# A change to a kernel

A Trainium2 kernel in Tile for eight cores. Each change is traced through the code before it is run; then its result is given, and at the end why.

## The inputs

From the reference program:

~~~python
kernel_name = 'mk_cond_seq_d2_seqx_r4_63f1ce'
~~~

The reference program's inputs, by name, type and shape, before any split over the cores:

~~~text
x: bfloat16 [64, 64, 256]
cond_256: bfloat16 [64, 64]
L0_cond_attn_gamma_w: bfloat16 [256, 64]
L0_cond_attn_beta_w: bfloat16 [256, 64]
L0_cond_W_q: bfloat16 [256, 256]
L0_cond_W_k: bfloat16 [256, 256]
L0_cond_W_v: bfloat16 [256, 256]
L0_cond_W_o: bfloat16 [256, 256]
L0_cond_attn_alpha_w: bfloat16 [256, 64]
L0_cond_ffn_gamma_w: bfloat16 [256, 64]
L0_cond_ffn_beta_w: bfloat16 [256, 64]
L0_cond_gate_w: bfloat16 [1024, 256]
L0_cond_hidden_w: bfloat16 [1024, 256]
L0_cond_out_w: bfloat16 [256, 1024]
L0_cond_out_b: bfloat16 [256]
L0_cond_ffn_alpha_w: bfloat16 [256, 64]
L1_cond_weight: bfloat16 [256]
L1_cond_bias: bfloat16 [256]
L1_cond_lin_w: bfloat16 [256, 64]
L1_cond_lin_b: bfloat16 [256]
~~~

## The kernel

This version passes the check below.

~~~python
import numpy as np
import ml_dtypes
import concourse.bass as bass
from concourse import mybir
BF = mybir.dt.bfloat16
F32 = mybir.dt.float32
ALU = mybir.AluOpType
ACTF = mybir.ActivationFunctionType
AX = mybir.AxisListType
ALL = ("core_a", "core_b", "hbm")
def input_shard_spec():
    return {"x": (ALL, None, None), "cond_256": (ALL, None)}
def kernel(tc, ins, outs):
    nc = tc.nc
    out = outs[0]
    pe, dve, act, pool, sp = nc.tensor, nc.vector, nc.scalar, nc.gpsimd, nc.sync
    tab = np.zeros((128, 160), np.float32)
    tab[:, :128] = np.eye(128)
    for p in range(128):
        tab[p, 128 + (p // 64) * 16:128 + (p // 64) * 16 + 16] = 1.0
    tab_d = nc.inline_tensor(tab.astype(ml_dtypes.bfloat16), name="ctab")
    e8 = np.zeros((8, 512), np.float32)
    for b in range(8):
        e8[b, b * 64:(b + 1) * 64] = 1.0
    e8_d = nc.inline_tensor(e8.astype(ml_dtypes.bfloat16), name="ce8")
    msk = np.zeros((128, 2), np.float32)
    for p in range(128):
        msk[p, (p // 16) % 2] = 1.0
    msk_d = nc.inline_tensor(msk, name="cmsk")
    def bc(ap, shape):
        return ap.to_broadcast(shape)
    with (
        tc.sbuf_pool(name="w", bufs=1) as W,
        tc.sbuf_pool(name="act", bufs=1) as A,
        tc.sbuf_pool(name="tmp", bufs=2) as T,
        tc.psum_pool(name="ps", bufs=4) as PM,
        tc.psum_pool(name="pss", bufs=4) as PSS,
    ):
        x_sb = A.tile([128, 4, 256], BF, name="x_sb")
        sp.dma_start(out=x_sb[:], in_=ins["x"][:, :, :].rearrange("b l d -> (b l) d").rearrange("(t p) d -> p t d", p=128))
        cst = W.tile([128, 160], BF, name="cst")
        act.dma_start(out=cst[:], in_=tab_d[:, :])
        ident = cst[:, 0:128]
        onesbd = cst[:, 128:160]
        E8 = W.tile([8, 512], BF, name="E8")
        act.dma_start(out=E8[:], in_=e8_d[:, :])
        mk = W.tile([128, 2], F32, name="mk")
        act.dma_start(out=mk[:], in_=msk_d[:, :])
        cond = W.tile([8, 64], BF, name="cond")
        act.dma_start(out=cond[:], in_=ins["cond_256"][:, :])
        wc = W.tile([128, 2, 8, 64], BF, name="wc")
        names = ["L0_cond_attn_gamma_w", "L0_cond_attn_alpha_w", "L0_cond_ffn_gamma_w", "L0_cond_ffn_alpha_w",
                 "L0_cond_attn_beta_w", "L0_cond_ffn_beta_w", "L1_cond_lin_w"]
        for i, n in enumerate(names):
            (sp if i % 2 else act).dma_start(out=wc[:, :, i, :], in_=ins[n][:, :].rearrange("(c p) t -> p c t", p=128))
        wnat = {}
        for n in ["L0_cond_W_q", "L0_cond_W_k", "L0_cond_W_v", "L0_cond_W_o"]:
            wnat[n] = W.tile([128, 2, 256], BF, name=n)
            sp.dma_start(out=wnat[n][:], in_=ins[n][:, :].rearrange("(c p) d -> p c d", p=128))
        gate_n = W.tile([128, 8, 256], BF, name="gate_n")
        sp.dma_start(out=gate_n[:], in_=ins["L0_cond_gate_w"][:, :].rearrange("(c p) d -> p c d", p=128))
        hid_n = W.tile([128, 8, 256], BF, name="hid_n")
        act.dma_start(out=hid_n[:], in_=ins["L0_cond_hidden_w"][:, :].rearrange("(c p) d -> p c d", p=128))
        ow_n = W.tile([128, 2, 1024], BF, name="ow_n")
        sp.dma_start(out=ow_n[:], in_=ins["L0_cond_out_w"][:, :].rearrange("(c p) d -> p c d", p=128))
        rows = W.tile([1, 2, 256], BF, name="rows")
        act.dma_start(out=rows[:, 0, :], in_=ins["L0_cond_out_b"][None, :])
        act.dma_start(out=rows[:, 1, :], in_=ins["L1_cond_lin_b"][None, :])
        wb = W.tile([128, 2, 256], BF, name="wb")
        pool.dma_start(out=wb[:, 0, :], in_=ins["L1_cond_weight"][:].partition_broadcast(128))
        pool.dma_start(out=wb[:, 1, :], in_=ins["L1_cond_bias"][:].partition_broadcast(128))
        one1 = W.tile([1, 128], BF, name="one1")
        pool.memset(one1[:], 1.0)
        nhalf = W.tile([128, 4], F32, name="nhalf")
        pool.memset(nhalf[:], -0.5)
        vbd = A.tile([128, 8, 8, 2, 16], BF, name="vbd")
        pool.memset(vbd[:], 0.0)
        cp = [0]
        def evac(o, i):
            cp[0] += 1
            if cp[0] % 2:
                dve.tensor_copy(out=o, in_=i)
            else:
                act.copy(out=o, in_=i)
        cond2 = W.tile([8, 2, 64], BF, name="cond2")
        for h in range(2):
            dve.tensor_copy(out=cond2[:, h, :], in_=cond[:])
        p = PM.tile([128, 512], F32, tag="mm", name="p_t")
        pe.matmul(p[:], lhsT=cond2[:].rearrange("p a b -> p (a b)"), rhs=E8[:], start=True, stop=True)
        tT = W.tile([128, 512], BF, name="tT")
        dve.tensor_copy(out=tT[:], in_=p[:])
        p = PM.tile([128, 4, 256], BF, tag="mm", name="p_wc")
        for pr in range(4):
            for c in range(2):
                if pr < 3:
                    pe.transpose(p[:, pr, c * 128:(c + 1) * 128], wc[:, c, 2 * pr:2 * pr + 2, :].rearrange("p a b -> p (a b)"), ident)
                else:
                    pe.transpose(p[0:64, pr, c * 128:(c + 1) * 128], wc[:, c, 6, :], ident)
        wcT = W.tile([128, 4, 256], BF, name="wcT")
        dve.tensor_copy(out=wcT[:, 0:3, :], in_=p[:, 0:3, :])
        dve.tensor_copy(out=wcT[0:64, 3, :], in_=p[0:64, 3, :])
        def cw(i):
            h = i % 2
            return wcT[h * 64:(h + 1) * 64, i // 2, :], tT[h * 64:(h + 1) * 64, :]
        nat = {}
        for key, i in (("g1", 0), ("a1", 1), ("g2", 2), ("a2", 3)):
            w_, t_ = cw(i)
            nat[key] = A.tile([128, 4, 256], BF, name="nat_" + key)
            for h in range(2):
                p = PM.tile([128, 2, 256], F32, tag="mm", name="p_nat")
                for j in range(2):
                    t = 2 * h + j
                    pe.matmul(p[:, j, :], lhsT=t_[:, t * 128:(t + 1) * 128], rhs=w_, start=True, stop=True)
                evac(nat[key][:, 2 * h:2 * h + 2, :], p[:])
        W2 = W.tile([128, 256], BF, name="W2")
        pool.tensor_tensor(out=W2[:], in0=wb[:, 0, :], in1=wb[:, 0, :], op=ALU.mult)
        B2 = A.tile([128, 4, 256], F32, name="B2")
        w_, t_ = cw(6)
        tar = A.tile([128, 4, 256], F32, name="tar")
        for h in range(2):
            p = PM.tile([128, 2, 256], F32, tag="mm", name="p_tar")
            for j in range(2):
                t = 2 * h + j
                pe.matmul(p[:, j, :], lhsT=t_[:, t * 128:(t + 1) * 128], rhs=w_, start=True, stop=False)
                pe.matmul(p[:, j, :], lhsT=one1[:], rhs=rows[:, 1, :], start=False, stop=True)
            act.activation(out=tar[:, 2 * h:2 * h + 2, :], in_=p[:], func=ACTF.Tanh)
        for t in range(4):
            pool.tensor_tensor(out=tar[:, t, :], in0=tar[:, t, :], in1=wb[:, 1, :], op=ALU.add)
            pool.tensor_tensor(out=tar[:, t, :], in0=tar[:, t, :], in1=wb[:, 0, :], op=ALU.mult)
            pool.tensor_tensor(out=B2[:, t, :], in0=tar[:, t, :], in1=wb[:, 1, :], op=ALU.add)
        def transpose_w(dst, src_blocks):
            n = len(src_blocks)
            for s in range(0, n, 8):
                m = min(8, n - s)
                p = PM.tile([128, 1024], BF, tag="mm", name="p_wt")
                for j in range(m):
                    pe.transpose(p[:, j * 128:(j + 1) * 128], src_blocks[s + j], ident)
                evac(dst[:, s * 128:(s + m) * 128], p[:, :m * 128])
        wT = {}
        for n in ["L0_cond_W_q", "L0_cond_W_k", "L0_cond_W_v"]:
            wT[n] = W.tile([128, 2, 256], BF, name=n + "T")
            transpose_w(wT[n][:].rearrange("p a b -> p (a b)"),
                        [wnat[n][:, oc, kc * 128:(kc + 1) * 128] for kc in range(2) for oc in range(2)])
        woT = W.tile([128, 2, 256], BF, name="woT")
        wop = W.tile([128, 2, 2, 4, 2, 16], BF, name="wop")
        for oc in range(2):
            for c in range(2):
                pool.tensor_copy(out=wop[:, oc, :, :, c, :],
                                 in_=wnat["L0_cond_W_o"][:, oc, c * 128:(c + 1) * 128].rearrange("p (r h d) -> p h r d", r=4, h=2, d=16))
        transpose_w(woT[:].rearrange("p a b -> p (a b)"),
                    [wop[:, oc, h2].rearrange("p r c d -> p (r c d)") for h2 in range(2) for oc in range(2)])
        gT = W.tile([128, 2, 1024], BF, name="gT")
        transpose_w(gT[:].rearrange("p a b -> p (a b)"),
                    [gate_n[:, oc, kc * 128:(kc + 1) * 128] for kc in range(2) for oc in range(8)])
        uT = W.tile([128, 2, 1024], BF, name="uT")
        transpose_w(uT[:].rearrange("p a b -> p (a b)"),
                    [hid_n[:, oc, kc * 128:(kc + 1) * 128] for kc in range(2) for oc in range(8)])
        owT = W.tile([128, 8, 256], BF, name="owT")
        transpose_w(owT[:].rearrange("p a b -> p (a b)"),
                    [ow_n[:, oc, kc * 128:(kc + 1) * 128] for kc in range(8) for oc in range(2)])
        def rstd_of(ss, n, inv, eps, key):
            ms = T.tile([128, n], F32, tag="ms" + key, name="ms")
            dve.tensor_scalar(out=ms[:], in0=ss, scalar1=inv, scalar2=eps, op0=ALU.mult, op1=ALU.add)
            r = T.tile([128, n], F32, tag="r" + key, name="r")
            pool.tensor_tensor(out=r[:], in0=ms[:], in1=nhalf[:, :n], op=ALU.pow)
            return r
        def ada_norm(src, tiles, gkey, bi, dst, key):
            n = len(tiles)
            ss = T.tile([128, n], F32, tag="ss" + key, name="ss")
            for j, t in enumerate(tiles):
                sq = T.tile([128, 256], BF, tag="sq" + key, name="sq")
                act.activation(out=sq[:], in_=src(t), func=ACTF.Square, accum_out=ss[:, j:j + 1])
            r = rstd_of(ss[:], n, 1.0 / 256, 1e-6, key)
            hn = T.tile([128, n, 256], BF, tag="hn" + key, name="hn")
            w_, t_ = cw(bi)
            p = PM.tile([128, 2, n * 128], F32, tag="mm", name="p_hT")
            for j, t in enumerate(tiles):
                dve.scalar_tensor_tensor(out=hn[:, j, :], in0=src(t), scalar=r[:, j:j + 1], in1=nat[gkey][:, t, :],
                                         op0=ALU.mult, op1=ALU.mult)
                for c in range(2):
                    o = p[:, c, j * 128:(j + 1) * 128]
                    pe.matmul(o, lhsT=hn[:, j, c * 128:(c + 1) * 128], rhs=ident, start=True, stop=False)
                    pe.matmul(o, lhsT=w_[:, c * 128:(c + 1) * 128], rhs=t_[:, t * 128:(t + 1) * 128], start=False, stop=True)
            evac(dst, p[:])
        h1T = A.tile([128, 2, 512], BF, name="h1T")
        x1 = A.tile([128, 4, 256], F32, name="x1")
        h2T = A.tile([128, 2, 512], BF, name="h2T")
        actT = A.tile([128, 8, 512], BF, name="actT")
        res = A.tile([128, 4, 256], BF, name="res")
        def attention(hf):
            tiles = [2 * hf, 2 * hf + 1]
            tok = slice(hf * 256, hf * 256 + 256)
            ada_norm(lambda t: x_sb[:, t, :], tiles, "g1", 4, h1T[:, :, tok], "a")
            qb = T.tile([128, 2, 4, 2, 64], BF, tag="qb", name="qb")
            kT = T.tile([128, 2, 4, 64], BF, tag="kT", name="kT")
            p = PM.tile([128, 2, 4, 64], F32, tag="mm", name="p_q")
            for c in range(2):
                for kc in range(2):
                    pe.matmul(p[:, c], lhsT=wT["L0_cond_W_q"][:, kc, c * 128:(c + 1) * 128], rhs=h1T[:, kc, tok],
                              start=kc == 0, stop=kc == 1)
            for h2 in range(2):
                if h2 == 0:
                    dve.tensor_scalar(out=qb[:, :, :, h2, :], in0=p[:], scalar1=mk[:, h2:h2 + 1], scalar2=None, op0=ALU.mult)
                else:
                    act.activation(out=qb[:, :, :, h2, :], in_=p[:], func=ACTF.Copy, scale=mk[:, h2:h2 + 1])
            p = PM.tile([128, 2, 4, 64], F32, tag="mm", name="p_k")
            for c in range(2):
                for kc in range(2):
                    pe.matmul(p[:, c], lhsT=wT["L0_cond_W_k"][:, kc, c * 128:(c + 1) * 128], rhs=h1T[:, kc, tok],
                              start=kc == 0, stop=kc == 1)
            evac(kT[:], p[:])
            p = PM.tile([128, 4, 128], F32, tag="mm", name="p_v")
            for j in range(4):
                b = hf * 4 + j
                for kc in range(2):
                    for c in range(2):
                        pe.matmul(p[c * 64:(c + 1) * 64, j, :], lhsT=h1T[:, kc, b * 64:(b + 1) * 64],
                                  rhs=wT["L0_cond_W_v"][:, kc, c * 128:(c + 1) * 128], start=kc == 0, stop=kc == 1,
                                  skip_group_check=True)
            for c in range(2):
                evac(vbd[c * 64:(c + 1) * 64, hf * 4:hf * 4 + 4, :, c, :],
                     p[c * 64:(c + 1) * 64].rearrange("p b (h d) -> p b h d", d=16))
            S = [PSS.tile([128, 4, 2, 64], F32, tag="s", name="S") for r in range(4)]
            for b in range(4):
                for c in range(2):
                    for r in range(4):
                        ps_ = slice(32 * r, 32 * r + 32)
                        pe.matmul(S[r][:, b, c, :], lhsT=qb[ps_, c, b].rearrange("p a b -> p (a b)"), rhs=kT[ps_, c, b, :],
                                  start=(b == 0 and c == 0), stop=False, tile_position=(32 * r, 0), skip_group_check=True)
            negM = T.tile([128, 4, 8], BF, tag="negM", name="negM")
            P = T.tile([128, 4, 4, 128], BF, tag="P", name="P")
            PT = T.tile([128, 4, 4, 128], BF, tag="PT", name="PT")
            for r in range(4):
                dve.tensor_reduce(out=negM[:, r, :], in_=S[r][:].rearrange("p b c k -> p (b c) k"), axis=AX.X, op=ALU.max, negate=True)
                pe.matmul(S[r][:].rearrange("p b c k -> p (b c) k"), lhsT=ident, rhs=negM[:, r, :, None].to_broadcast([128, 8, 64]),
                          start=False, stop=True, skip_group_check=True)
                act.activation(out=P[:, r], in_=S[r][:].rearrange("p b c k -> p b (c k)"), func=ACTF.Exp, scale=0.25)
            for rp in range(2):
                p = PM.tile([128, 2, 4, 128], BF, tag="mm", name="p_pt")
                for j in range(2):
                    for b in range(4):
                        pe.transpose(p[:, j, b, :], P[:, 2 * rp + j, b, :], ident)
                evac(PT[:, 2 * rp:2 * rp + 2], p[:])
            pO = PM.tile([128, 2, 4, 64], F32, tag="mm", name="p_o")
            pL = PM.tile([128, 4, 2, 64], F32, tag="mm", name="p_l")
            for b in range(4):
                for h2 in range(2):
                    for r in range(4):
                        pe.matmul(pO[32 * r:32 * r + 32, h2, b, :],
                                  lhsT=vbd[:, hf * 4 + b, 2 * r + h2].rearrange("p c d -> p (c d)"),
                                  rhs=PT[:, r, b, h2 * 64:(h2 + 1) * 64], start=True, stop=True, skip_group_check=True)
            for r in range(4):
                pe.matmul(pL[32 * r:32 * r + 32].rearrange("p a b c -> p (a b c)"), lhsT=onesbd,
                          rhs=PT[:, r].rearrange("p a b -> p (a b)"), start=True, stop=True, skip_group_check=True)
            R = T.tile([128, 4, 2, 64], F32, tag="R", name="R")
            dve.reciprocal(out=R[:], in_=pL[:])
            OT = T.tile([128, 2, 4, 64], BF, tag="OT", name="OT")
            dve.tensor_tensor(out=OT[:], in0=pO[:], in1=R[:].rearrange("p b h q -> p h b q"), op=ALU.mult)
            p = PM.tile([128, 2, 256], F32, tag="mm", name="p_wo")
            for j in range(2):
                for h2 in range(2):
                    pe.matmul(p[:, j, :], lhsT=OT[:, h2, 2 * j:2 * j + 2, :].rearrange("p a b -> p (a b)"), rhs=woT[:, h2, :],
                              start=h2 == 0, stop=h2 == 1)
            tmp = T.tile([128, 2, 256], F32, tag="t1", name="t1")
            dve.tensor_tensor(out=tmp[:], in0=p[:], in1=nat["a1"][:, tiles[0]:tiles[0] + 2, :], op=ALU.mult)
            pool.tensor_tensor(out=x1[:, tiles[0]:tiles[0] + 2, :], in0=tmp[:], in1=x_sb[:, tiles[0]:tiles[0] + 2, :], op=ALU.add)
        def ffn(hf):
            tiles = [2 * hf, 2 * hf + 1]
            tok = slice(hf * 256, hf * 256 + 256)
            ada_norm(lambda t: x1[:, t, :], tiles, "g2", 5, h2T[:, :, tok], "f")
            for hp in range(4):
                pg = PM.tile([128, 2, 256], F32, tag="mm", name="p_g")
                pu = PM.tile([128, 2, 256], F32, tag="mm", name="p_u")
                for j in range(2):
                    hc = 2 * hp + j
                    for kc in range(2):
                        pe.matmul(pg[:, j, :], lhsT=gT[:, kc, hc * 128:(hc + 1) * 128], rhs=h2T[:, kc, tok], start=kc == 0, stop=kc == 1)
                    for kc in range(2):
                        pe.matmul(pu[:, j, :], lhsT=uT[:, kc, hc * 128:(hc + 1) * 128], rhs=h2T[:, kc, tok], start=kc == 0, stop=kc == 1)
                sg = T.tile([128, 2, 256], BF, tag="sg", name="sg")
                act.activation(out=sg[:], in_=pg[:], func=ACTF.Silu)
                dve.tensor_tensor(out=actT[:, 2 * hp:2 * hp + 2, tok], in0=pu[:], in1=sg[:], op=ALU.mult)
            py = PM.tile([128, 2, 256], F32, tag="mm", name="p_y")
            for j, t in enumerate(tiles):
                for hc in range(8):
                    pe.matmul(py[:, j, :], lhsT=actT[:, hc, t * 128:(t + 1) * 128], rhs=owT[:, hc, :], start=hc == 0, stop=False)
                pe.matmul(py[:, j, :], lhsT=one1[:], rhs=rows[:, 0, :], start=False, stop=True)
            tmp = T.tile([128, 2, 256], F32, tag="t2", name="t2")
            dve.tensor_tensor(out=tmp[:], in0=py[:], in1=nat["a2"][:, tiles[0]:tiles[0] + 2, :], op=ALU.mult)
            y = T.tile([128, 2, 256], F32, tag="y", name="y")
            pool.tensor_tensor(out=y[:], in0=tmp[:], in1=x1[:, tiles[0]:tiles[0] + 2, :], op=ALU.add)
            mv = T.tile([128, 2, 2], F32, tag="mv", name="mv")
            for j in range(2):
                st = T.tile([128, 6], F32, tag="st", name="st")
                dve.bn_stats(out=st[:], in_=y[:, j, :])
                dve.bn_aggr(out=mv[:, j, :], in_=st[:])
            r = rstd_of(mv[:, :, 1], 2, 1.0, 1e-5, "l")
            for j, t in enumerate(tiles):
                n = T.tile([128, 256], F32, tag="n", name="n")
                dve.tensor_scalar(out=n[:], in0=y[:, j, :], scalar1=mv[:, j, 0:1], scalar2=r[:, j:j + 1], op0=ALU.subtract, op1=ALU.mult)
                dve.tensor_tensor(out=n[:], in0=n[:], in1=W2[:], op=ALU.mult)
                dve.tensor_tensor(out=res[:, t, :], in0=n[:], in1=B2[:, t, :], op=ALU.add)
        attention(0)
        attention(1)
        ffn(0)
        ffn(1)
        every = A.tile([128, 8, 1024], BF, name="every")
        with tc.collective(replica_groups=[list(range(8))], shared_outs=[every[:]], sems=1) as cc:
            (recv,) = cc.sems
            inc = cc.remote_dma_broadcast_einops(every[:], res[:].rearrange("p t d -> p (t d)"), remote_sem=recv, repeat="R p f -> S p R f")
            cc.wait_inc(recv, inc, acquire=[every[:]])
        of = out[:, :, :].rearrange("b l d -> (b l) d").rearrange("(r t p) d -> r p t d", r=8, p=128)
        for r in range(8):
            (sp if r % 2 else act).dma_start(out=of[r], in_=every[:, r, :].rearrange("p (t d) -> p t d", t=4))
~~~

## The check

Each version is built for the chip and then run in the instruction-level simulator with its race detector on. The run must end, and the outputs must be finite and agree with the reference within bounds. A version can fail by a data race, a semaphore race, a deadlock, NaN or inf, wrong values, a read of memory that it has not written, or a refusal by the build. The simulator fills memory that was never written with NaN and refuses most reads of bytes that still belong to an earlier tile. Tile gives a tile its slot at its first write; tiles of one tag take their slots in the order in which the code first writes them, while other ready work may be reordered; a deadlock over slots is found when the kernel is built. The race detector takes semaphore waits and drains, with what follows from them, as order. Queue order serves between TensorE's matmuls and transposes, except in the row-tile case below; on another engine it does not order a compute instruction's write after an earlier compute instruction's read, whatever the distance. It also counts as data races, when nothing orders them, two engines on one PSUM bank and 32-partition quadrant, reads included; two matmuls from different row tiles of one tiling mode into one bank and quadrant; and two Pool instructions in which different Q7 cores both read or both write the same 16 partitions, the cores being counted from each operand's start partition. A wait on an engine's compute instruction covers its earlier compute instructions. Most reads of SBUF or PSUM bytes last written under another tensor's name are refused, padding included.

## Change 1, to the kernel above

~~~diff
--- before.py
+++ after.py
@@ -14,166 +14,180 @@
     nc = tc.nc
     out = outs[0]
     pe, dve, act, pool, sp = nc.tensor, nc.vector, nc.scalar, nc.gpsimd, nc.sync
-    tab = np.zeros((128, 160), np.float32)
-    tab[:, :128] = np.eye(128)
-    for p in range(128):
-        tab[p, 128 + (p // 64) * 16:128 + (p // 64) * 16 + 16] = 1.0
-    tab_d = nc.inline_tensor(tab.astype(ml_dtypes.bfloat16), name="ctab")
-    e8 = np.zeros((8, 512), np.float32)
-    for b in range(8):
-        e8[b, b * 64:(b + 1) * 64] = 1.0
-    e8_d = nc.inline_tensor(e8.astype(ml_dtypes.bfloat16), name="ce8")
+    id_d = nc.inline_tensor(np.eye(128, dtype=np.float32).astype(ml_dtypes.bfloat16), name="cident")
     msk = np.zeros((128, 2), np.float32)
     for p in range(128):
         msk[p, (p // 16) % 2] = 1.0
     msk_d = nc.inline_tensor(msk, name="cmsk")
-    def bc(ap, shape):
-        return ap.to_broadcast(shape)
     with (
         tc.sbuf_pool(name="w", bufs=1) as W,
         tc.sbuf_pool(name="act", bufs=1) as A,
         tc.sbuf_pool(name="tmp", bufs=2) as T,
-        tc.psum_pool(name="ps", bufs=4) as PM,
         tc.psum_pool(name="pss", bufs=4) as PSS,
+        tc.psum_pool(name="psm", bufs=2) as PMM,
+        tc.psum_pool(name="psf", bufs=2) as PFL,
     ):
         x_sb = A.tile([128, 4, 256], BF, name="x_sb")
-        sp.dma_start(out=x_sb[:], in_=ins["x"][:, :, :].rearrange("b l d -> (b l) d").rearrange("(t p) d -> p t d", p=128))
-        cst = W.tile([128, 160], BF, name="cst")
-        act.dma_start(out=cst[:], in_=tab_d[:, :])
-        ident = cst[:, 0:128]
-        onesbd = cst[:, 128:160]
-        E8 = W.tile([8, 512], BF, name="E8")
-        act.dma_start(out=E8[:], in_=e8_d[:, :])
+        xv = ins["x"][:, :, :].rearrange("b l d -> (b l) d").rearrange("(t p) d -> p t d", p=128)
+        idt = W.tile([128, 128], BF, name="idt")
+        ident = idt[:, :]
+        cond2 = W.tile([8, 2, 64], BF, name="cond2")
+        wc = W.tile([128, 2, 8, 64], BF, name="wc")
         mk = W.tile([128, 2], F32, name="mk")
+        wnat = {}
+        cnames = ["L0_cond_attn_gamma_w", "L0_cond_attn_beta_w", "L0_cond_attn_alpha_w", "L0_cond_ffn_gamma_w",
+                  "L0_cond_ffn_beta_w", "L0_cond_ffn_alpha_w", "L1_cond_lin_w"]
+        def ld_c(eng, i):
+            eng.dma_start(out=wc[:, :, i, :], in_=ins[cnames[i]][:, :].rearrange("(c p) t -> p c t", p=128))
+        def ld_w(eng, n, rows_, cols):
+            wnat[n] = W.tile([128, rows_ // 128, cols], BF, name=n)
+            eng.dma_start(out=wnat[n][:], in_=ins[n][:, :].rearrange("(c p) d -> p c d", p=128))
+        act.dma_start(out=cond2[:], in_=ins["cond_256"][:, None, :].to_broadcast([8, 2, 64]))
+        sp.dma_start(out=x_sb[:, 0:2, :], in_=xv[:, 0:2, :])
+        act.dma_start(out=idt[:], in_=id_d[:, :])
+        ld_c(sp, 0)
+        ld_c(act, 1)
+        ld_w(sp, "L0_cond_W_q", 256, 256)
         act.dma_start(out=mk[:], in_=msk_d[:, :])
-        cond = W.tile([8, 64], BF, name="cond")
-        act.dma_start(out=cond[:], in_=ins["cond_256"][:, :])
-        wc = W.tile([128, 2, 8, 64], BF, name="wc")
-        names = ["L0_cond_attn_gamma_w", "L0_cond_attn_alpha_w", "L0_cond_ffn_gamma_w", "L0_cond_ffn_alpha_w",
-                 "L0_cond_attn_beta_w", "L0_cond_ffn_beta_w", "L1_cond_lin_w"]
-        for i, n in enumerate(names):
-            (sp if i % 2 else act).dma_start(out=wc[:, :, i, :], in_=ins[n][:, :].rearrange("(c p) t -> p c t", p=128))
-        wnat = {}
-        for n in ["L0_cond_W_q", "L0_cond_W_k", "L0_cond_W_v", "L0_cond_W_o"]:
-            wnat[n] = W.tile([128, 2, 256], BF, name=n)
-            sp.dma_start(out=wnat[n][:], in_=ins[n][:, :].rearrange("(c p) d -> p c d", p=128))
-        gate_n = W.tile([128, 8, 256], BF, name="gate_n")
-        sp.dma_start(out=gate_n[:], in_=ins["L0_cond_gate_w"][:, :].rearrange("(c p) d -> p c d", p=128))
-        hid_n = W.tile([128, 8, 256], BF, name="hid_n")
-        act.dma_start(out=hid_n[:], in_=ins["L0_cond_hidden_w"][:, :].rearrange("(c p) d -> p c d", p=128))
-        ow_n = W.tile([128, 2, 1024], BF, name="ow_n")
-        sp.dma_start(out=ow_n[:], in_=ins["L0_cond_out_w"][:, :].rearrange("(c p) d -> p c d", p=128))
+        ld_w(act, "L0_cond_W_k", 256, 256)
+        ld_w(sp, "L0_cond_W_v", 256, 256)
+        sp.dma_start(out=x_sb[:, 2:4, :], in_=xv[:, 2:4, :])
+        ld_c(act, 2)
+        ld_w(sp, "L0_cond_W_o", 256, 256)
+        ld_c(act, 3)
+        ld_w(sp, "L0_cond_gate_w", 1024, 256)
+        ld_c(act, 4)
+        ld_w(act, "L0_cond_hidden_w", 1024, 256)
+        ld_w(sp, "L0_cond_out_w", 256, 1024)
+        ld_c(act, 5)
+        ld_c(act, 6)
         rows = W.tile([1, 2, 256], BF, name="rows")
-        act.dma_start(out=rows[:, 0, :], in_=ins["L0_cond_out_b"][None, :])
-        act.dma_start(out=rows[:, 1, :], in_=ins["L1_cond_lin_b"][None, :])
         wb = W.tile([128, 2, 256], BF, name="wb")
+        pool.dma_start(out=rows[:, 0, :], in_=ins["L0_cond_out_b"][None, :])
+        pool.dma_start(out=rows[:, 1, :], in_=ins["L1_cond_lin_b"][None, :])
         pool.dma_start(out=wb[:, 0, :], in_=ins["L1_cond_weight"][:].partition_broadcast(128))
         pool.dma_start(out=wb[:, 1, :], in_=ins["L1_cond_bias"][:].partition_broadcast(128))
         one1 = W.tile([1, 128], BF, name="one1")
-        pool.memset(one1[:], 1.0)
         nhalf = W.tile([128, 4], F32, name="nhalf")
         pool.memset(nhalf[:], -0.5)
-        vbd = A.tile([128, 8, 8, 2, 16], BF, name="vbd")
+        epsc = W.tile([128, 2, 4], F32, name="epsc")
+        pool.memset(epsc[:, 0, :], 1e-6)
+        pool.memset(epsc[:, 1, :], 1e-5)
+        pool.memset(one1[:], 1.0)
+        vbd = A.tile([128, 8, 8, 34], BF, name="vbd")
         pool.memset(vbd[:], 0.0)
-        cp = [0]
-        def evac(o, i):
-            cp[0] += 1
-            if cp[0] % 2:
+        pool.memset(vbd[0:64, :, :, 32:33], 1.0)
+        pool.memset(vbd[64:128, :, :, 33:34], 1.0)
+        def evac(o, i, e):
+            if e == "d":
                 dve.tensor_copy(out=o, in_=i)
             else:
                 act.copy(out=o, in_=i)
-        cond2 = W.tile([8, 2, 64], BF, name="cond2")
-        for h in range(2):
-            dve.tensor_copy(out=cond2[:, h, :], in_=cond[:])
-        p = PM.tile([128, 512], F32, tag="mm", name="p_t")
-        pe.matmul(p[:], lhsT=cond2[:].rearrange("p a b -> p (a b)"), rhs=E8[:], start=True, stop=True)
+        p = PFL.tile([128, 8], F32, tag="fl", name="p_t")
+        pe.matmul(p[:], lhsT=cond2[:].rearrange("p a b -> p (a b)"), rhs=idt[0:8, 0:8], start=True, stop=True)
         tT = W.tile([128, 512], BF, name="tT")
-        dve.tensor_copy(out=tT[:], in_=p[:])
-        p = PM.tile([128, 4, 256], BF, tag="mm", name="p_wc")
-        for pr in range(4):
+        dve.tensor_copy(out=tT[:].rearrange("p (b l) -> p b l", b=8), in_=p[:, :, None].to_broadcast([128, 8, 64]))
+        wcT = W.tile([128, 4, 256], BF, name="wcT")
+        def cond_pair(pr, e):
+            p = PFL.tile([128, 256], BF, tag="fl", name="p_wc")
+            k = 128 if pr < 3 else 64
             for c in range(2):
-                if pr < 3:
-                    pe.transpose(p[:, pr, c * 128:(c + 1) * 128], wc[:, c, 2 * pr:2 * pr + 2, :].rearrange("p a b -> p (a b)"), ident)
-                else:
-                    pe.transpose(p[0:64, pr, c * 128:(c + 1) * 128], wc[:, c, 6, :], ident)
-        wcT = W.tile([128, 4, 256], BF, name="wcT")
-        dve.tensor_copy(out=wcT[:, 0:3, :], in_=p[:, 0:3, :])
-        dve.tensor_copy(out=wcT[0:64, 3, :], in_=p[0:64, 3, :])
+                pe.transpose(p[0:k, c * 128:(c + 1) * 128],
+                             wc[:, c, 2 * pr:2 * pr + k // 64, :].rearrange("p a b -> p (a b)"), ident)
+            evac(wcT[0:k, pr, :], p[0:k, :], e)
         def cw(i):
             h = i % 2
             return wcT[h * 64:(h + 1) * 64, i // 2, :], tT[h * 64:(h + 1) * 64, :]
         nat = {}
-        for key, i in (("g1", 0), ("a1", 1), ("g2", 2), ("a2", 3)):
+        def make_nat(key, i, h, e):
             w_, t_ = cw(i)
-            nat[key] = A.tile([128, 4, 256], BF, name="nat_" + key)
+            if h == 0:
+                nat[key] = A.tile([128, 4, 256], BF, name="nat_" + key)
+            p = PFL.tile([128, 2, 256], F32, tag="fl", name="p_nat")
+            for j in range(2):
+                t = 2 * h + j
+                pe.matmul(p[:, j, :], lhsT=t_[:, t * 128:(t + 1) * 128], rhs=w_, start=True, stop=True)
+            evac(nat[key][:, 2 * h:2 * h + 2, :], p[:], e)
+        def transpose_w(dst, src_blocks, engs):
+            n = len(src_blocks)
+            for k, s in enumerate(range(0, n, 8)):
+                m = min(8, n - s)
+                p = PFL.tile([128, 1024], BF, tag="fl", name="p_wt")
+                for j in range(m):
+                    pe.transpose(p[:, j * 128:(j + 1) * 128], src_blocks[s + j], ident)
+                evac(dst[:, s * 128:(s + m) * 128], p[:, :m * 128], engs[k % len(engs)])
+        wT = {}
+        def make_qkv(n, e):
+            wT[n] = W.tile([128, 2, 256], BF, name=n + "T")
+            transpose_w(wT[n][:].rearrange("p a b -> p (a b)"),
+                        [wnat[n][:, oc, kc * 128:(kc + 1) * 128] for kc in range(2) for oc in range(2)], e)
+        cond_pair(0, "d")
+        make_nat("g1", 0, 0, "d")
+        make_qkv("L0_cond_W_q", "a")
+        make_qkv("L0_cond_W_k", "d")
+        make_qkv("L0_cond_W_v", "a")
+        make_nat("g1", 0, 1, "d")
+        woT = W.tile([128, 2, 256], BF, name="woT")
+        gT = W.tile([128, 2, 1024], BF, name="gT")
+        uT = W.tile([128, 2, 1024], BF, name="uT")
+        owT = W.tile([128, 8, 256], BF, name="owT")
+        W2 = W.tile([128, 256], BF, name="W2")
+        Cb = W.tile([128, 256], F32, name="Cb")
+        B2 = A.tile([128, 4, 256], F32, name="B2")
+        tar = A.tile([128, 4, 256], F32, name="tar")
+        def setup_rest():
+            cond_pair(1, "a")
+            make_nat("a1", 2, 0, "a")
+            make_nat("a1", 2, 1, "d")
+            wop = W.tile([128, 2, 2, 4, 2, 16], BF, name="wop")
+            for oc in range(2):
+                for c in range(2):
+                    pool.tensor_copy(out=wop[:, oc, :, :, c, :],
+                                     in_=wnat["L0_cond_W_o"][:, oc, c * 128:(c + 1) * 128].rearrange("p (r h d) -> p h r d", r=4, h=2, d=16))
+            transpose_w(woT[:].rearrange("p a b -> p (a b)"),
+                        [wop[:, oc, h2].rearrange("p r c d -> p (r c d)") for h2 in range(2) for oc in range(2)], "d")
+            make_nat("g2", 3, 0, "a")
+            transpose_w(gT[:].rearrange("p a b -> p (a b)"),
+                        [wnat["L0_cond_gate_w"][:, oc, kc * 128:(kc + 1) * 128] for kc in range(2) for oc in range(8)], "da")
+            transpose_w(uT[:].rearrange("p a b -> p (a b)"),
+                        [wnat["L0_cond_hidden_w"][:, oc, kc * 128:(kc + 1) * 128] for kc in range(2) for oc in range(8)], "da")
+            cond_pair(2, "d")
+            make_nat("g2", 3, 1, "a")
+            transpose_w(owT[:].rearrange("p a b -> p (a b)"),
+                        [wnat["L0_cond_out_w"][:, oc, kc * 128:(kc + 1) * 128] for kc in range(8) for oc in range(2)], "da")
+            make_nat("a2", 5, 0, "a")
+            make_nat("a2", 5, 1, "a")
+            cond_pair(3, "d")
+            pool.tensor_tensor(out=W2[:], in0=wb[:, 0, :], in1=wb[:, 0, :], op=ALU.mult)
+            pool.tensor_tensor(out=Cb[:], in0=wb[:, 0, :], in1=wb[:, 1, :], op=ALU.mult)
+            pool.tensor_tensor(out=Cb[:], in0=Cb[:], in1=wb[:, 1, :], op=ALU.add)
+            w_, t_ = cw(6)
             for h in range(2):
-                p = PM.tile([128, 2, 256], F32, tag="mm", name="p_nat")
+                p = PFL.tile([128, 2, 256], F32, tag="fl", name="p_tar")
                 for j in range(2):
                     t = 2 * h + j
-                    pe.matmul(p[:, j, :], lhsT=t_[:, t * 128:(t + 1) * 128], rhs=w_, start=True, stop=True)
-                evac(nat[key][:, 2 * h:2 * h + 2, :], p[:])
-        W2 = W.tile([128, 256], BF, name="W2")
-        pool.tensor_tensor(out=W2[:], in0=wb[:, 0, :], in1=wb[:, 0, :], op=ALU.mult)
-        B2 = A.tile([128, 4, 256], F32, name="B2")
-        w_, t_ = cw(6)
-        tar = A.tile([128, 4, 256], F32, name="tar")
-        for h in range(2):
-            p = PM.tile([128, 2, 256], F32, tag="mm", name="p_tar")
-            for j in range(2):
-                t = 2 * h + j
-                pe.matmul(p[:, j, :], lhsT=t_[:, t * 128:(t + 1) * 128], rhs=w_, start=True, stop=False)
-                pe.matmul(p[:, j, :], lhsT=one1[:], rhs=rows[:, 1, :], start=False, stop=True)
-            act.activation(out=tar[:, 2 * h:2 * h + 2, :], in_=p[:], func=ACTF.Tanh)
-        for t in range(4):
-            pool.tensor_tensor(out=tar[:, t, :], in0=tar[:, t, :], in1=wb[:, 1, :], op=ALU.add)
-            pool.tensor_tensor(out=tar[:, t, :], in0=tar[:, t, :], in1=wb[:, 0, :], op=ALU.mult)
-            pool.tensor_tensor(out=B2[:, t, :], in0=tar[:, t, :], in1=wb[:, 1, :], op=ALU.add)
-        def transpose_w(dst, src_blocks):
-            n = len(src_blocks)
-            for s in range(0, n, 8):
-                m = min(8, n - s)
-                p = PM.tile([128, 1024], BF, tag="mm", name="p_wt")
-                for j in range(m):
-                    pe.transpose(p[:, j * 128:(j + 1) * 128], src_blocks[s + j], ident)
-                evac(dst[:, s * 128:(s + m) * 128], p[:, :m * 128])
-        wT = {}
-        for n in ["L0_cond_W_q", "L0_cond_W_k", "L0_cond_W_v"]:
-            wT[n] = W.tile([128, 2, 256], BF, name=n + "T")
-            transpose_w(wT[n][:].rearrange("p a b -> p (a b)"),
-                        [wnat[n][:, oc, kc * 128:(kc + 1) * 128] for kc in range(2) for oc in range(2)])
-        woT = W.tile([128, 2, 256], BF, name="woT")
-        wop = W.tile([128, 2, 2, 4, 2, 16], BF, name="wop")
-        for oc in range(2):
-            for c in range(2):
-                pool.tensor_copy(out=wop[:, oc, :, :, c, :],
-                                 in_=wnat["L0_cond_W_o"][:, oc, c * 128:(c + 1) * 128].rearrange("p (r h d) -> p h r d", r=4, h=2, d=16))
-        transpose_w(woT[:].rearrange("p a b -> p (a b)"),
-                    [wop[:, oc, h2].rearrange("p r c d -> p (r c d)") for h2 in range(2) for oc in range(2)])
-        gT = W.tile([128, 2, 1024], BF, name="gT")
-        transpose_w(gT[:].rearrange("p a b -> p (a b)"),
-                    [gate_n[:, oc, kc * 128:(kc + 1) * 128] for kc in range(2) for oc in range(8)])
-        uT = W.tile([128, 2, 1024], BF, name="uT")
-        transpose_w(uT[:].rearrange("p a b -> p (a b)"),
-                    [hid_n[:, oc, kc * 128:(kc + 1) * 128] for kc in range(2) for oc in range(8)])
-        owT = W.tile([128, 8, 256], BF, name="owT")
-        transpose_w(owT[:].rearrange("p a b -> p (a b)"),
-                    [ow_n[:, oc, kc * 128:(kc + 1) * 128] for kc in range(8) for oc in range(2)])
-        def rstd_of(ss, n, inv, eps, key):
-            ms = T.tile([128, n], F32, tag="ms" + key, name="ms")
-            dve.tensor_scalar(out=ms[:], in0=ss, scalar1=inv, scalar2=eps, op0=ALU.mult, op1=ALU.add)
+                    pe.matmul(p[:, j, :], lhsT=t_[:, t * 128:(t + 1) * 128], rhs=w_, start=True, stop=False)
+                    pe.matmul(p[:, j, :], lhsT=one1[:], rhs=rows[:, 1, :], start=False, stop=True)
+                act.activation(out=tar[:, 2 * h:2 * h + 2, :], in_=p[:], func=ACTF.Tanh)
+                for t in (2 * h, 2 * h + 1):
+                    pool.tensor_tensor(out=tar[:, t, :], in0=tar[:, t, :], in1=wb[:, 0, :], op=ALU.mult)
+                    pool.tensor_tensor(out=B2[:, t, :], in0=tar[:, t, :], in1=Cb[:], op=ALU.add)
+        def rstd_of(ms, n, eps, key):
             r = T.tile([128, n], F32, tag="r" + key, name="r")
-            pool.tensor_tensor(out=r[:], in0=ms[:], in1=nhalf[:, :n], op=ALU.pow)
+            me = T.tile([128, n], F32, tag="me" + key, name="me")
+            pool.tensor_tensor(out=me[:], in0=ms, in1=epsc[:, eps, :n], op=ALU.add)
+            pool.tensor_tensor(out=r[:], in0=me[:], in1=nhalf[:, :n], op=ALU.pow)
             return r
-        def ada_norm(src, tiles, gkey, bi, dst, key):
+        def ada_norm(src, tiles, gkey, bi, dst, key, e):
             n = len(tiles)
             ss = T.tile([128, n], F32, tag="ss" + key, name="ss")
             for j, t in enumerate(tiles):
                 sq = T.tile([128, 256], BF, tag="sq" + key, name="sq")
-                act.activation(out=sq[:], in_=src(t), func=ACTF.Square, accum_out=ss[:, j:j + 1])
-            r = rstd_of(ss[:], n, 1.0 / 256, 1e-6, key)
+                act.activation(out=sq[:], in_=src(t), func=ACTF.Square, scale=0.0625, accum_out=ss[:, j:j + 1])
+            r = rstd_of(ss[:], n, 0, key)
             hn = T.tile([128, n, 256], BF, tag="hn" + key, name="hn")
             w_, t_ = cw(bi)
-            p = PM.tile([128, 2, n * 128], F32, tag="mm", name="p_hT")
+            p = PMM.tile([128, 2, n * 128], F32, tag="mm", name="p_hT")
             for j, t in enumerate(tiles):
                 dve.scalar_tensor_tensor(out=hn[:, j, :], in0=src(t), scalar=r[:, j:j + 1], in1=nat[gkey][:, t, :],
                                          op0=ALU.mult, op1=ALU.mult)
@@ -181,35 +195,46 @@
                     o = p[:, c, j * 128:(j + 1) * 128]
                     pe.matmul(o, lhsT=hn[:, j, c * 128:(c + 1) * 128], rhs=ident, start=True, stop=False)
                     pe.matmul(o, lhsT=w_[:, c * 128:(c + 1) * 128], rhs=t_[:, t * 128:(t + 1) * 128], start=False, stop=True)
-            evac(dst, p[:])
+            evac(dst, p[:], e)
         h1T = A.tile([128, 2, 512], BF, name="h1T")
-        x1 = A.tile([128, 4, 256], F32, name="x1")
         h2T = A.tile([128, 2, 512], BF, name="h2T")
+        t1 = A.tile([128, 4, 256], BF, name="t1")
         actT = A.tile([128, 8, 512], BF, name="actT")
         res = A.tile([128, 4, 256], BF, name="res")
+        x1p = {}
         def attention(hf):
             tiles = [2 * hf, 2 * hf + 1]
             tok = slice(hf * 256, hf * 256 + 256)
-            ada_norm(lambda t: x_sb[:, t, :], tiles, "g1", 4, h1T[:, :, tok], "a")
+            ada_norm(lambda t: x_sb[:, t, :], tiles, "g1", 1, h1T[:, :, tok], "a", "a")
+            yield
             qb = T.tile([128, 2, 4, 2, 64], BF, tag="qb", name="qb")
             kT = T.tile([128, 2, 4, 64], BF, tag="kT", name="kT")
-            p = PM.tile([128, 2, 4, 64], F32, tag="mm", name="p_q")
+            p = PMM.tile([128, 2, 4, 64], F32, tag="mm", name="p_q")
             for c in range(2):
                 for kc in range(2):
                     pe.matmul(p[:, c], lhsT=wT["L0_cond_W_q"][:, kc, c * 128:(c + 1) * 128], rhs=h1T[:, kc, tok],
                               start=kc == 0, stop=kc == 1)
-            for h2 in range(2):
-                if h2 == 0:
-                    dve.tensor_scalar(out=qb[:, :, :, h2, :], in0=p[:], scalar1=mk[:, h2:h2 + 1], scalar2=None, op0=ALU.mult)
-                else:
-                    act.activation(out=qb[:, :, :, h2, :], in_=p[:], func=ACTF.Copy, scale=mk[:, h2:h2 + 1])
-            p = PM.tile([128, 2, 4, 64], F32, tag="mm", name="p_k")
+            dve.tensor_scalar(out=qb[:, :, :, 0, :], in0=p[:], scalar1=mk[:, 0:1], scalar2=None, op0=ALU.mult)
+            act.activation(out=qb[:, :, :, 1, :], in_=p[:], func=ACTF.Copy, scale=mk[:, 1:2])
+            p = PMM.tile([128, 2, 4, 64], F32, tag="mm", name="p_k")
             for c in range(2):
                 for kc in range(2):
                     pe.matmul(p[:, c], lhsT=wT["L0_cond_W_k"][:, kc, c * 128:(c + 1) * 128], rhs=h1T[:, kc, tok],
                               start=kc == 0, stop=kc == 1)
-            evac(kT[:], p[:])
-            p = PM.tile([128, 4, 128], F32, tag="mm", name="p_v")
+            evac(kT[:], p[:], "a")
+            yield
+            S = [PSS.tile([128, 4, 2, 64], F32, tag="s", name="S") for r in range(4)]
+            for b in range(4):
+                for c in range(2):
+                    for r in range(4):
+                        ps_ = slice(32 * r, 32 * r + 32)
+                        pe.matmul(S[r][:, b, c, :], lhsT=qb[ps_, c, b].rearrange("p a b -> p (a b)"), rhs=kT[ps_, c, b, :],
+                                  start=True, stop=True, tile_position=(32 * r, 0), skip_group_check=True)
+            negM = T.tile([128, 4, 4, 2], BF, tag="negM", name="negM")
+            PT = T.tile([128, 4, 4, 128], BF, tag="PT", name="PT")
+            for r in range(4):
+                dve.tensor_reduce(out=negM[:, r], in_=S[r][:], axis=AX.X, op=ALU.max, negate=True)
+            p = PMM.tile([128, 4, 128], F32, tag="mm", name="p_v")
             for j in range(4):
                 b = hf * 4 + j
                 for kc in range(2):
@@ -218,59 +243,63 @@
                                   rhs=wT["L0_cond_W_v"][:, kc, c * 128:(c + 1) * 128], start=kc == 0, stop=kc == 1,
                                   skip_group_check=True)
             for c in range(2):
-                evac(vbd[c * 64:(c + 1) * 64, hf * 4:hf * 4 + 4, :, c, :],
-                     p[c * 64:(c + 1) * 64].rearrange("p b (h d) -> p b h d", d=16))
-            S = [PSS.tile([128, 4, 2, 64], F32, tag="s", name="S") for r in range(4)]
-            for b in range(4):
-                for c in range(2):
+                evac(vbd[c * 64:(c + 1) * 64, hf * 4:hf * 4 + 4, :, c * 16:(c + 1) * 16],
+                     p[c * 64:(c + 1) * 64].rearrange("p b (h d) -> p b h d", d=16), "a")
+            yield
+            for r in range(4):
+                ST = PSS.tile([128, 4, 128], F32, tag="s", name="ST")
+                ps_ = slice(32 * r, 32 * r + 32)
+                for b in range(4):
+                    for c in range(2):
+                        pe.matmul(ST[c * 64:(c + 1) * 64, b, :], lhsT=kT[ps_, c, b, :],
+                                  rhs=qb[ps_, c, b].rearrange("p a b -> p (a b)"),
+                                  start=b == 0, stop=False, tile_position=(32 * r, 64 * c), skip_group_check=True)
+                for b in range(4):
+                    for c in range(2):
+                        pe.matmul(ST[c * 64:(c + 1) * 64, b, :], lhsT=negM[:, r, b, c:c + 1].to_broadcast([128, 64]),
+                                  rhs=ident, start=False, stop=b == 3, tile_position=(0, 64 * c), skip_group_check=True)
+                act.activation(out=PT[:, r], in_=ST[:], func=ACTF.Exp, scale=0.25)
+            yield
+            OT = T.tile([128, 2, 4, 64], BF, tag="OT", name="OT")
+            pT = PMM.tile([128, 4, 128], BF, tag="mm", name="p_ot")
+            for j in range(2):
+                pO = PMM.tile([128, 2, 4, 34], F32, tag="mm", name="p_o")
+                for bb in range(2):
+                    b = 2 * j + bb
                     for r in range(4):
-                        ps_ = slice(32 * r, 32 * r + 32)
-                        pe.matmul(S[r][:, b, c, :], lhsT=qb[ps_, c, b].rearrange("p a b -> p (a b)"), rhs=kT[ps_, c, b, :],
-                                  start=(b == 0 and c == 0), stop=False, tile_position=(32 * r, 0), skip_group_check=True)
-            negM = T.tile([128, 4, 8], BF, tag="negM", name="negM")
-            P = T.tile([128, 4, 4, 128], BF, tag="P", name="P")
-            PT = T.tile([128, 4, 4, 128], BF, tag="PT", name="PT")
-            for r in range(4):
-                dve.tensor_reduce(out=negM[:, r, :], in_=S[r][:].rearrange("p b c k -> p (b c) k"), axis=AX.X, op=ALU.max, negate=True)
-                pe.matmul(S[r][:].rearrange("p b c k -> p (b c) k"), lhsT=ident, rhs=negM[:, r, :, None].to_broadcast([128, 8, 64]),
-                          start=False, stop=True, skip_group_check=True)
-                act.activation(out=P[:, r], in_=S[r][:].rearrange("p b c k -> p b (c k)"), func=ACTF.Exp, scale=0.25)
-            for rp in range(2):
-                p = PM.tile([128, 2, 4, 128], BF, tag="mm", name="p_pt")
-                for j in range(2):
-                    for b in range(4):
-                        pe.transpose(p[:, j, b, :], P[:, 2 * rp + j, b, :], ident)
-                evac(PT[:, 2 * rp:2 * rp + 2], p[:])
-            pO = PM.tile([128, 2, 4, 64], F32, tag="mm", name="p_o")
-            pL = PM.tile([128, 4, 2, 64], F32, tag="mm", name="p_l")
-            for b in range(4):
-                for h2 in range(2):
-                    for r in range(4):
-                        pe.matmul(pO[32 * r:32 * r + 32, h2, b, :],
-                                  lhsT=vbd[:, hf * 4 + b, 2 * r + h2].rearrange("p c d -> p (c d)"),
-                                  rhs=PT[:, r, b, h2 * 64:(h2 + 1) * 64], start=True, stop=True, skip_group_check=True)
-            for r in range(4):
-                pe.matmul(pL[32 * r:32 * r + 32].rearrange("p a b c -> p (a b c)"), lhsT=onesbd,
-                          rhs=PT[:, r].rearrange("p a b -> p (a b)"), start=True, stop=True, skip_group_check=True)
-            R = T.tile([128, 4, 2, 64], F32, tag="R", name="R")
-            dve.reciprocal(out=R[:], in_=pL[:])
-            OT = T.tile([128, 2, 4, 64], BF, tag="OT", name="OT")
-            dve.tensor_tensor(out=OT[:], in0=pO[:], in1=R[:].rearrange("p b h q -> p h b q"), op=ALU.mult)
-            p = PM.tile([128, 2, 256], F32, tag="mm", name="p_wo")
+                        for h2 in range(2):
+                            pe.matmul(pO[64 * h2:64 * h2 + 64, bb, r, :], lhsT=PT[:, r, b, h2 * 64:(h2 + 1) * 64],
+                                      rhs=vbd[:, hf * 4 + b, 2 * r + h2, :], start=True, stop=True, skip_group_check=True)
+                R = T.tile([128, 2, 4, 2], F32, tag="R", name="R")
+                dve.reciprocal(out=R[:], in_=pO[:, :, :, 32:34])
+                On = T.tile([128, 2, 4, 2, 16], BF, tag="On", name="On")
+                for bb in range(2):
+                    dve.tensor_tensor(out=On[:, bb], in0=pO[:, bb, :, 0:32].rearrange("p r (c d) -> p r c d", c=2),
+                                      in1=R[:, bb, :, :, None].to_broadcast([128, 4, 2, 16]), op=ALU.mult)
+                for bb in range(2):
+                    pe.transpose(pT[:, 2 * j + bb, :], On[:, bb].rearrange("p r c d -> p (r c d)"), ident)
+            evac(OT[:], pT[:].rearrange("p b (h q) -> p h b q", h=2), "a")
+            yield
+            p = PMM.tile([128, 2, 256], F32, tag="mm", name="p_wo")
             for j in range(2):
                 for h2 in range(2):
                     pe.matmul(p[:, j, :], lhsT=OT[:, h2, 2 * j:2 * j + 2, :].rearrange("p a b -> p (a b)"), rhs=woT[:, h2, :],
                               start=h2 == 0, stop=h2 == 1)
-            tmp = T.tile([128, 2, 256], F32, tag="t1", name="t1")
-            dve.tensor_tensor(out=tmp[:], in0=p[:], in1=nat["a1"][:, tiles[0]:tiles[0] + 2, :], op=ALU.mult)
-            pool.tensor_tensor(out=x1[:, tiles[0]:tiles[0] + 2, :], in0=tmp[:], in1=x_sb[:, tiles[0]:tiles[0] + 2, :], op=ALU.add)
+            ts = slice(tiles[0], tiles[0] + 2)
+            dve.tensor_tensor(out=t1[:, ts, :], in0=p[:], in1=nat["a1"][:, ts, :], op=ALU.mult)
+            q = PMM.tile([128, 2, 256], F32, tag="mm", name="x1p")
+            pe.matmul(q[:], lhsT=ident, rhs=x_sb[:, ts, :], start=True, stop=False)
+            pe.matmul(q[:], lhsT=ident, rhs=t1[:, ts, :], start=False, stop=True)
+            x1p[hf] = q
+            yield
+            ada_norm(lambda t: x1p[hf][:, t - 2 * hf, :], tiles, "g2", 4, h2T[:, :, tok], "f", "a")
         def ffn(hf):
             tiles = [2 * hf, 2 * hf + 1]
+            ts = slice(tiles[0], tiles[0] + 2)
             tok = slice(hf * 256, hf * 256 + 256)
-            ada_norm(lambda t: x1[:, t, :], tiles, "g2", 5, h2T[:, :, tok], "f")
             for hp in range(4):
-                pg = PM.tile([128, 2, 256], F32, tag="mm", name="p_g")
-                pu = PM.tile([128, 2, 256], F32, tag="mm", name="p_u")
+                pg = PSS.tile([128, 2, 256], F32, tag="s", name="p_g")
+                pu = PSS.tile([128, 2, 256], F32, tag="s", name="p_u")
                 for j in range(2):
                     hc = 2 * hp + j
                     for kc in range(2):
@@ -280,30 +309,42 @@
                 sg = T.tile([128, 2, 256], BF, tag="sg", name="sg")
                 act.activation(out=sg[:], in_=pg[:], func=ACTF.Silu)
                 dve.tensor_tensor(out=actT[:, 2 * hp:2 * hp + 2, tok], in0=pu[:], in1=sg[:], op=ALU.mult)
-            py = PM.tile([128, 2, 256], F32, tag="mm", name="p_y")
+            yield
+            py = PFL.tile([128, 2, 256], F32, tag="fl", name="p_y")
             for j, t in enumerate(tiles):
                 for hc in range(8):
                     pe.matmul(py[:, j, :], lhsT=actT[:, hc, t * 128:(t + 1) * 128], rhs=owT[:, hc, :], start=hc == 0, stop=False)
                 pe.matmul(py[:, j, :], lhsT=one1[:], rhs=rows[:, 0, :], start=False, stop=True)
-            tmp = T.tile([128, 2, 256], F32, tag="t2", name="t2")
-            dve.tensor_tensor(out=tmp[:], in0=py[:], in1=nat["a2"][:, tiles[0]:tiles[0] + 2, :], op=ALU.mult)
-            y = T.tile([128, 2, 256], F32, tag="y", name="y")
-            pool.tensor_tensor(out=y[:], in0=tmp[:], in1=x1[:, tiles[0]:tiles[0] + 2, :], op=ALU.add)
+            t2 = T.tile([128, 2, 256], BF, tag="t2", name="t2")
+            dve.tensor_tensor(out=t2[:], in0=py[:], in1=nat["a2"][:, ts, :], op=ALU.mult)
+            y = PMM.tile([128, 2, 256], F32, tag="mm", name="p_yy")
+            pe.matmul(y[:], lhsT=ident, rhs=x_sb[:, ts, :], start=True, stop=False)
+            pe.matmul(y[:], lhsT=ident, rhs=t1[:, ts, :], start=False, stop=False)
+            pe.matmul(y[:], lhsT=ident, rhs=t2[:], start=False, stop=True)
             mv = T.tile([128, 2, 2], F32, tag="mv", name="mv")
             for j in range(2):
                 st = T.tile([128, 6], F32, tag="st", name="st")
                 dve.bn_stats(out=st[:], in_=y[:, j, :])
                 dve.bn_aggr(out=mv[:, j, :], in_=st[:])
-            r = rstd_of(mv[:, :, 1], 2, 1.0, 1e-5, "l")
+            r = rstd_of(mv[:, :, 1], 2, 1, "l")
             for j, t in enumerate(tiles):
-                n = T.tile([128, 256], F32, tag="n", name="n")
-                dve.tensor_scalar(out=n[:], in0=y[:, j, :], scalar1=mv[:, j, 0:1], scalar2=r[:, j:j + 1], op0=ALU.subtract, op1=ALU.mult)
-                dve.tensor_tensor(out=n[:], in0=n[:], in1=W2[:], op=ALU.mult)
-                dve.tensor_tensor(out=res[:, t, :], in0=n[:], in1=B2[:, t, :], op=ALU.add)
-        attention(0)
-        attention(1)
-        ffn(0)
-        ffn(1)
+                z = T.tile([128, 256], F32, tag="z", name="z")
+                dve.scalar_tensor_tensor(out=z[:], in0=y[:, j, :], scalar=mv[:, j, 0:1], in1=W2[:], op0=ALU.subtract, op1=ALU.mult)
+                dve.scalar_tensor_tensor(out=res[:, t, :], in0=z[:], scalar=r[:, j:j + 1], in1=B2[:, t, :], op0=ALU.mult, op1=ALU.add)
+        def run(*gens):
+            live = list(gens)
+            while live:
+                live = [g for g in live if next(g, StopIteration) is not StopIteration]
+        a0, a1 = attention(0), attention(1)
+        next(a0)
+        next(a0)
+        next(a0)
+        next(a1)
+        setup_rest()
+        run(a0)
+        run(a1)
+        run(ffn(0))
+        run(ffn(1))
         every = A.tile([128, 8, 1024], BF, name="every")
         with tc.collective(replica_groups=[list(range(8))], shared_outs=[every[:]], sems=1) as cc:
             (recv,) = cc.sems
~~~

### Trace

**Step 1. The hunks in order.**
- Tables: `ctab` and `ce8` go, `cident` comes. `onesbd`, `E8` and `bc` go.
- Pools: `ps` (4 banks) becomes `psm` (2) and `psf` (2). `pss` stays at 4.
- Loads: `x_sb` arrives in two halves, `cond2` by a broadcast DMA, and `cnames` is reordered.
- Pool setup: `epsc` is new. `vbd` becomes `[128, 8, 8, 34]` with two more memsets, on partitions 0:64 and 64:128.
- Setup is split into `cond_pair`, `make_nat`, `make_qkv` and `setup_rest`.
- `rstd_of` runs wholly on Pool, and `Square` takes `scale=0.0625`.
- Attention becomes a generator with new tiles `ST`, `pO` with 34 columns, `pT`, `On` and `x1p`.
- `ffn` uses tags "s", "fl" and "mm" and sums the residual on TensorE. The tail is driven by `next` and `run`.

**Step 2. PSUM space and slots.** 4 + 2 + 2 = 8 banks. The largest tiles are 2048 bytes, and `pO` is 2·4·34·4 = 1088. Do two "mm" slots suffice in the output section? First writes run `pO`(j=0), `pT`, `pO`(j=1). The second `pO` needs only the first one's slot, whose readers `reciprocal` and the two `On` products need nothing later. `p_wo` and `q` follow once `pO` and `pT` are read. `x1p` then holds one slot, and `p_hT` takes the one `p_wo` leaves after the `t1` product. No cycle arises. In setup each "fl" tile is evacuated before a third is needed. In `ffn`, pairs `pg` and `pu` turn over four "s" slots.

**Step 3. Generator order.** Three `next(a0)` reach the yield after `p_v`, and `next(a1)` runs its first `ada_norm`. Are weights traced before use? `g1` uses index 0 and beta index 1, both in pair 0. `setup_rest` makes pair 1 before indices 2 and 3, pair 2 before index 5 and before `ada_norm(... "g2", 4 ...)`, and pair 3 before `cw(6)`. `make_nat("g1", 0, 1, "d")` precedes `a1`. In `run`, `next` returns `None` until exhaustion, so every body finishes.

**Step 4. Conditioning values.** `p_t` is `cond2` transposed by an 8×8 identity, giving `[128, 8]`, and the copy repeats each column 64 times. That equals the former `E8` product. For pair 3, k = 64 and the slice is `6:7`, so only loaded columns are read.

**Step 5. Scores.** `S[r]` now holds closed matmuls into separate columns. Clearing bits leaves data, so the reduction reads sound values. In `ST`, b = 0 starts c = 0 (quadrants 0 and 1) and then c = 1 (quadrants 2 and 3). For b = 1 to 3 the bits are clear and the write overwrites. The second loop adds `negM`: the sum over k of `negM[k]·ident[k, n]` is `negM[n]`, the query's negated maximum. This matches.

Do row tiles clash? Within one `ST` every first-loop matmul uses row 32r. The second loop has K = 128, another tiling mode, and the stated race concerns row tiles of one mode. Different r use different banks. Closed by `ST = PSS.tile(...)` inside the r loop.

**Step 6. Output of attention.** `PT` has partitions (c, k). `vbd` places values at `c * 16`, and ones at column 32 for partitions 0:64 and 33 for 64:128. `pO[..., 32+c]` is then the softmax denominator for c. `On` is (h2 q) by (r c d); its transpose gives rows 32r + 16c + d, the order of `wop`. Values hold.

**Step 7. Norms and tail.** (x/16)² sums to the mean square. `Cb` = w·b + b, and tar·w + `Cb` equals the former expression. `z` times `r` plus `B2` is the former `res`. `x1p` is read by ScalarE squares and then by VectorE. The second read waits for `r`, which depends on both squares. No Pool operand is in PSUM.

**Step 8. The Pool memsets.** The lines are:

`pool.memset(vbd[:], 0.0)`
`pool.memset(vbd[0:64, :, :, 32:33], 1.0)`
`pool.memset(vbd[64:128, :, :, 33:34], 1.0)`

Every other Pool compute operand starts at partition 0. With cores counted from the operand's start, the third memset puts core 0 on partitions 64 to 79, core 1 on 80 to 95, and so on to core 3 on 112 to 127. The first memset has cores 4 to 7 on those partitions. The Trainium skill, on the GPSIMD engine, states that consecutive Pool instructions are no barrier between Q7 cores and that a semaphore wait is needed. Is there one? For the first memset against the third, the bytes overlap (column 33), so Tile records a write-after-write dependency. Whether it becomes a wait on Pool's own semaphore is not printed.

**Step 9. The instruction after it.** The next Pool compute is `pool.tensor_tensor(out=me[:], in0=ms, in1=epsc[:, eps, :n], op=ALU.add)` from `ada_norm` of half 0. Its output starts at partition 0, so core 4 writes partitions 64 to 79, where core 0 of the third memset writes. Its dependencies are `ss` from ScalarE and `epsc` from a memset issued before `vbd`. A wait on the `epsc` memset covers earlier instructions, not the later `vbd` ones. Does ScalarE carry the order? The squares read `x_sb` only; ScalarE first touches `vbd` in the evacuation of `p_v`, later. `me` and `vbd` share no bytes, so Tile has no data dependency to turn into a wait. By the check's wording, which names partitions and not bytes, this pair is a write-write race. The same holds for `r`.

**Step 10. Remaining places.** The broadcast stationary `negM[:, r, b, c:c + 1].to_broadcast([128, 64])` is a zero-step element pattern; dim 0 still steps one row. `t1`, `t2` and `x_sb` are written under their own names before the residual sums. `res` and the collective are unchanged.

**Step 11. Weighing.** Values, slots and banks trace clean. The one new hazard is the Pool memset starting at partition 64, which moves cores 0 to 3 onto partitions that cores 4 to 7 write in neighbouring Pool instructions, with no printed dependency ordering it before the `me` add. The forecast is a data race. The doubt is whether the detector asks for shared bytes and whether Tile waits between Pool instructions of its own accord.

Verdict before the run: it fails with a data race (chance of passing: 40 in 100).

### Result

The version passed the check.

## Why change 1 passed

A near version was refused by the build:

~~~text
ValueError: I-215: Engine Pool is invalid for TensorScalarPtr instruction. Must be DVE. A scalar_tensor_tensor runs only on the Vector engine (DVE), and the compiler refuses the program. Use nc.vector.scalar_tensor_tensor
~~~

From that version to this one:

~~~diff
--- before.py
+++ after.py
@@ -71,4 +71,7 @@
         nhalf = W.tile([128, 4], F32, name="nhalf")
         pool.memset(nhalf[:], -0.5)
+        epsc = W.tile([128, 2, 4], F32, name="epsc")
+        pool.memset(epsc[:, 0, :], 1e-6)
+        pool.memset(epsc[:, 1, :], 1e-5)
         pool.memset(one1[:], 1.0)
         vbd = A.tile([128, 8, 8, 34], BF, name="vbd")
@@ -172,5 +175,7 @@
         def rstd_of(ms, n, eps, key):
             r = T.tile([128, n], F32, tag="r" + key, name="r")
-            pool.scalar_tensor_tensor(out=r[:], in0=ms, scalar=eps, in1=nhalf[:, :n], op0=ALU.add, op1=ALU.pow)
+            me = T.tile([128, n], F32, tag="me" + key, name="me")
+            pool.tensor_tensor(out=me[:], in0=ms, in1=epsc[:, eps, :n], op=ALU.add)
+            pool.tensor_tensor(out=r[:], in0=me[:], in1=nhalf[:, :n], op=ALU.pow)
             return r
         def ada_norm(src, tiles, gkey, bi, dst, key, e):
@@ -180,5 +185,5 @@
                 sq = T.tile([128, 256], BF, tag="sq" + key, name="sq")
                 act.activation(out=sq[:], in_=src(t), func=ACTF.Square, scale=0.0625, accum_out=ss[:, j:j + 1])
-            r = rstd_of(ss[:], n, 1e-6, key)
+            r = rstd_of(ss[:], n, 0, key)
             hn = T.tile([128, n, 256], BF, tag="hn" + key, name="hn")
             w_, t_ = cw(bi)
@@ -322,5 +327,5 @@
                 dve.bn_stats(out=st[:], in_=y[:, j, :])
                 dve.bn_aggr(out=mv[:, j, :], in_=st[:])
-            r = rstd_of(mv[:, :, 1], 2, 1e-5, "l")
+            r = rstd_of(mv[:, :, 1], 2, 1, "l")
             for j, t in enumerate(tiles):
                 z = T.tile([128, 256], F32, tag="z", name="z")
~~~

The place most easily broken is `rstd_of`, where an epsilon is added and the sum raised to a power on Pool. The near version did both in `pool.scalar_tensor_tensor(... op0=ALU.add, op1=ALU.pow)`. The build refused it: the message says this instruction runs only on the Vector engine. That rule comes from the message.

This version splits it into `pool.tensor_tensor(out=me[:], in0=ms, in1=epsc[:, eps, :n], op=ALU.add)` and a second `pool.tensor_tensor` with `ALU.pow`. The second form already stood in the passing kernel. The argument `eps` is now an index: 0 selects the row set to 1e-6, 1 the row set to 1e-5. Both calls have n = 2, inside the four columns, and both rows are memset before use. All operands are in SBUF.

The trace's own suspicion was `pool.memset(vbd[64:128, :, :, 33:34], 1.0)`, in which core 0 serves partitions 64 to 79 while core 4 serves them in operands starting at 0. That core mapping and hazard are real, but the detector reported no unordered pair. Likely Tile, which generates all semaphores, put a wait there; no printed line shows which. The near version stopped at the build, so it says nothing about this pair, and the pass settles nothing about the chip.

The trace in hindsight. Step 9 went wrong. It took `me` and `vbd` sharing no bytes to mean that nothing orders `pool.tensor_tensor(out=me[:], ...)` after the third memset. Step 8 had just noted that Tile's waits are not printed, so a race was inferred from an unseen schedule; Tile's stated job of generating every semaphore weighed against that.

"The same holds for `r`" is also false by the check's rules: `r` reads `me`, and a wait on `me` covers Pool's earlier instructions. For half 1, in the printed order, the Squares follow ScalarE's evacuation of half 0's `p_hT`, which through `hn` waits on half 0's `r`, a Pool instruction after the memsets; step 9 looked only at half 0.

Step 7 said "No Pool operand is in PSUM" but never asked whether Pool may run each instruction, nor matched the indices 0 and 1 to `epsc`. The passing kernel's `pool.tensor_tensor(... op=ALU.pow)` and the two `epsc` memsets would have closed both.

To carry over. When a fused scalar operation moves to Pool, check that Pool accepts that instruction form and that each constant row matches its index. Lack of shared bytes does not by itself show that Tile left two Pool instructions unordered.
